# A third staging buffer for the start of the FFN weight quantisation pipeline, with the first weight and x-tile loads reordered

A Trainium2 kernel in raw Bass, reviewed for correctness before it was run.

## The reference

~~~python
import numpy as np
import jax
import jax.numpy as jnp
def _softmax(x, axis=-1):
    return jax.nn.softmax(x, axis=axis)
def _gelu(x):
    return jax.nn.gelu(x, approximate=True)
def _silu(x):
    return jax.nn.silu(x)
def _sigmoid(x):
    return jax.nn.sigmoid(x)
def _layernorm(x, axis=-1, eps=1e-05):
    m = jnp.mean(x, axis=axis, keepdims=True)
    v = jnp.var(x, axis=axis, keepdims=True)
    return (x - m) / jnp.sqrt(v + eps)
def _scatter_add(tgt, idx, src, axis=0):
    return tgt.at[idx].add(src)
def _segment_sum(src, seg, n):
    return jax.ops.segment_sum(src, seg, n)
kernel_name = 'mk_adaln_ffn_d2_seqx_r4_05a06f'
def setup_inputs(seed: int=0):
    np.random.seed(seed)
    _w = jnp.asarray
    def _rec_inputs():
        import jax
        import jax.numpy as jnp
        _rk = jax.random.key(seed)
        x = -0.000125 + 0.9999 * jax.random.normal(jax.random.fold_in(_rk, 1), (16, 256, 512), jnp.float32)
        _lenS = 256 - jax.random.randint(jax.random.fold_in(_rk, 7), (16,), 0, max(1, 256 // 4) + 1, jnp.int32)
        _lenS2 = 256 - jax.random.randint(jax.random.fold_in(_rk, 8), (16,), 0, max(1, 256 // 4) + 1, jnp.int32)
        cond_2048 = 7.82532e-05 + 0.0100527 * jax.random.normal(jax.random.fold_in(_rk, 11), (16, 512), jnp.float32)
        return (x, cond_2048)
    x, cond_2048 = _rec_inputs()
    def _L0_cond_setup():
        import jax, jax.numpy as jnp
        import numpy as np
        NUM_BLOCKS = 8
        NUM_LAYERS = 4
        EPS = 1e-06
        key = jax.random.key(seed)
        ks = jax.random.split(key, 6)
        B, S, H = (4, 1024, 512)
        inputs = jax.random.normal(ks[0], (B, S, H), dtype=jnp.float32)
        query_vectors = jax.random.normal(ks[1], (NUM_LAYERS, H), dtype=jnp.float32) * 0.01
        lim = float(np.sqrt(6.0 / (H + H)))
        Wk = jax.random.uniform(ks[2], (H, H), minval=-lim, maxval=lim, dtype=jnp.float32)
        Wo = jax.random.uniform(ks[3], (H, H), minval=-lim, maxval=lim, dtype=jnp.float32)
        rms_weight = jnp.ones((H,), dtype=jnp.float32)
        ln_gamma = jnp.ones((H,), dtype=jnp.float32)
        ln_beta = jnp.zeros((H,), dtype=jnp.float32)
        return {'inputs': inputs, 'layer_idx': 1, 'rms_weight': rms_weight, 'query_vectors': query_vectors, 'Wk': Wk, 'Wo': Wo, 'ln_gamma': ln_gamma, 'ln_beta': ln_beta}
    _L0_cond_all = _L0_cond_setup()
    _L0_cond_in = {k: v for k, v in _L0_cond_all.items() if k in ('rms_weight', 'Wk', 'Wo', 'ln_gamma', 'ln_beta')}
    del _L0_cond_all
    def _L0_ffn_setup():
        import jax, jax.numpy as jnp
        import numpy as np
        BLOCK = 32
        SCALE_EMAX = 127.0
        def _quantize_elem(x, ebits, mfrac, max_norm):
            ax = jnp.abs(x)
            priv = jnp.floor(jnp.log2(jnp.where(ax == 0, 1.0, ax)))
            min_exp = float(-2 ** (ebits - 1) + 2)
            priv = jnp.maximum(priv, min_exp)
            scale = jnp.exp2(priv - mfrac)
            q = jnp.round(x / scale) * scale
            return jnp.clip(q, -max_norm, max_norm)
        def _quantize_mx(x, ebits, mfrac, emax_elem, max_norm):
            shp = x.shape
            xb = x.reshape(shp[:-1] + (shp[-1] // BLOCK, BLOCK))
            amax = jnp.max(jnp.abs(xb), axis=-1, keepdims=True)
            sexp = jnp.floor(jnp.log2(jnp.where(amax == 0, 1.0, amax))) - emax_elem
            sexp = jnp.clip(sexp, -SCALE_EMAX, SCALE_EMAX)
            scale = jnp.exp2(sexp)
            q = _quantize_elem(xb / scale, ebits, mfrac, max_norm) * scale
            return q.reshape(shp)
        def _q_act(x):
            return _quantize_mx(x, 2, 3.0, 2.0, 7.5)
        def _q_w(w):
            return _quantize_mx(w, 2, 1.0, 2.0, 6.0)
        def _mx_linear(x, w):
            return jnp.einsum('bsh,oh->bso', _q_act(x), _q_w(w))
        key = jax.random.key(seed)
        k1, k2, k3, k4 = jax.random.split(key, 4)
        B, S, H, I = (1, 1024, 512, 2048)
        x = jax.random.normal(k1, (B, S, H), dtype=jnp.float32)
        w_gate = jax.random.normal(k2, (I, H), dtype=jnp.float32) * 0.02
        w_up = jax.random.normal(k3, (I, H), dtype=jnp.float32) * 0.02
        w_down = jax.random.normal(k4, (H, I), dtype=jnp.float32) * 0.02
        return {'x': x, 'w_gate': w_gate, 'w_up': w_up, 'w_down': w_down}
    _L0_ffn_all = _L0_ffn_setup()
    _L0_ffn_in = {k: v for k, v in _L0_ffn_all.items() if k in ('w_gate', 'w_up', 'w_down')}
    del _L0_ffn_all
    def _L1_cond_setup():
        import jax, jax.numpy as jnp
        import numpy as np
        B, T, D = (16, 128, 512)
        key = jax.random.key(seed)
        k0, k1, k2, k3 = jax.random.split(key, 4)
        scale = 1.0 / np.sqrt(D)
        return {'initial_state': jax.random.normal(k0, (B, D), jnp.float32), 'inputs': jax.random.normal(k1, (B, T, D), jnp.float32), 'W_ih': jax.random.normal(k2, (D, 3 * D), jnp.float32) * scale, 'W_hh': jax.random.normal(k3, (D, 3 * D), jnp.float32) * scale, 'b_ih': jnp.zeros((3 * D,), jnp.float32), 'b_hh': jnp.zeros((3 * D,), jnp.float32)}
    _L1_cond_all = _L1_cond_setup()
    _L1_cond_in = {k: v for k, v in _L1_cond_all.items() if k in ('W_ih', 'W_hh', 'b_ih', 'b_hh')}
    del _L1_cond_all
    def _L1_ffn_setup():
        import jax, jax.numpy as jnp
        import numpy as np
        D_IN = 512
        D_OUT = 512
        RANK = 16
        N_EXPERTS = 16
        MAX_EXPERTS = 32
        ROUTER_HID = 64
        TOPK = 2
        ALPHA = 1.0
        def _forward(x, W, bias, rw1, rb1, rw2, rb2, A, B, gates):
            lead = x.shape[:-1]
            x_flat = x.reshape(-1, D_IN)
            n = x_flat.shape[0]
            feat = jax.lax.stop_gradient(x_flat)
            h = jax.nn.silu(feat @ rw1.T + rb1)
            logits = (h @ rw2.T + rb2)[:, :N_EXPERTS] + gates[None, :]
            topv, topi = jax.lax.top_k(logits, TOPK)
            sm = jax.nn.softmax(topv, axis=-1)
            rows = jnp.arange(n)[:, None]
            coeff = jnp.zeros_like(logits).at[rows, topi].set(sm)
            base = x_flat @ W.T + bias
            xa = jnp.einsum('ni,eri->ner', x_flat, A)
            wxa = xa * coeff[:, :, None]
            delta = jnp.einsum('ner,eor->no', wxa, B)
            out = base + ALPHA * delta
            return out.reshape(*lead, D_OUT)
        key = jax.random.key(seed)
        ks = jax.random.split(key, 10)
        s = 0.02
        x = jax.random.normal(ks[0], (4, 1024, D_IN), dtype=jnp.float32)
        W = jax.random.normal(ks[1], (D_OUT, D_IN), dtype=jnp.float32) * s
        bias = jax.random.normal(ks[2], (D_OUT,), dtype=jnp.float32) * s
        rw1 = jax.random.normal(ks[3], (ROUTER_HID, D_IN), dtype=jnp.float32) * s
        rb1 = jnp.zeros((ROUTER_HID,), dtype=jnp.float32)
        rw2 = jax.random.normal(ks[4], (MAX_EXPERTS, ROUTER_HID), dtype=jnp.float32) * s
        rb2 = jnp.zeros((MAX_EXPERTS,), dtype=jnp.float32)
        A = jax.random.normal(ks[5], (N_EXPERTS, RANK, D_IN), dtype=jnp.float32) * s
        B = jax.random.normal(ks[6], (N_EXPERTS, D_OUT, RANK), dtype=jnp.float32) * s
        gates = jnp.ones((N_EXPERTS,), dtype=jnp.float32)
        return {'x': x, 'W': W, 'bias': bias, 'rw1': rw1, 'rb1': rb1, 'rw2': rw2, 'rb2': rb2, 'A': A, 'B': B, 'gates': gates}
    _L1_ffn_all = _L1_ffn_setup()
    _L1_ffn_in = {k: v for k, v in _L1_ffn_all.items() if k in ('W', 'bias', 'rw1', 'rb1', 'rw2', 'rb2', 'A', 'B', 'gates')}
    del _L1_ffn_all
    return {'x': x, 'cond_2048': cond_2048, 'L0_cond_rms_weight': _L0_cond_in['rms_weight'], 'L0_cond_Wk': _L0_cond_in['Wk'], 'L0_cond_Wo': _L0_cond_in['Wo'], 'L0_cond_ln_gamma': _L0_cond_in['ln_gamma'], 'L0_cond_ln_beta': _L0_cond_in['ln_beta'], 'L0_ffn_w_gate': _L0_ffn_in['w_gate'], 'L0_ffn_w_up': _L0_ffn_in['w_up'], 'L0_ffn_w_down': _L0_ffn_in['w_down'], 'L1_cond_W_ih': _L1_cond_in['W_ih'], 'L1_cond_W_hh': _L1_cond_in['W_hh'], 'L1_cond_b_ih': _L1_cond_in['b_ih'], 'L1_cond_b_hh': _L1_cond_in['b_hh'], 'L1_ffn_W': _L1_ffn_in['W'], 'L1_ffn_bias': _L1_ffn_in['bias'], 'L1_ffn_rw1': _L1_ffn_in['rw1'], 'L1_ffn_rb1': _L1_ffn_in['rb1'], 'L1_ffn_rw2': _L1_ffn_in['rw2'], 'L1_ffn_rb2': _L1_ffn_in['rb2'], 'L1_ffn_A': _L1_ffn_in['A'], 'L1_ffn_B': _L1_ffn_in['B'], 'L1_ffn_gates': _L1_ffn_in['gates']}
def reference(x, cond_2048, L0_cond_rms_weight, L0_cond_Wk, L0_cond_Wo, L0_cond_ln_gamma, L0_cond_ln_beta, L0_ffn_w_gate, L0_ffn_w_up, L0_ffn_w_down, L1_cond_W_ih, L1_cond_W_hh, L1_cond_b_ih, L1_cond_b_hh, L1_ffn_W, L1_ffn_bias, L1_ffn_rw1, L1_ffn_rb1, L1_ffn_rw2, L1_ffn_rb2, L1_ffn_A, L1_ffn_B, L1_ffn_gates):
    import jax
    import jax.numpy as jnp
    def _L0_cond_ref(inputs, layer_idx, rms_weight, query_vectors, Wk, Wo, ln_gamma, ln_beta):
        import jax, jax.numpy as jnp
        import numpy as np
        NUM_BLOCKS = 8
        NUM_LAYERS = 4
        EPS = 1e-06
        B, S, H = inputs.shape
        block_size = max(1, S // NUM_BLOCKS)
        n_blocks = S // block_size
        block_repr = inputs.reshape(B, n_blocks, block_size, H).sum(axis=2)
        keys = jnp.einsum('bnh,kh->bnk', block_repr, Wk)
        rms = jnp.sqrt(jnp.mean(keys * keys, axis=-1, keepdims=True) + EPS)
        keys = keys / rms * rms_weight
        q = query_vectors[layer_idx]
        scores = jnp.einsum('bnh,h->bn', keys, q)
        attn = jax.nn.softmax(scores, axis=-1)
        attended = jnp.einsum('bn,bnh->bh', attn, block_repr)
        attended = jnp.broadcast_to(attended[:, None, :], (B, S, H))
        proj = jnp.einsum('bsh,kh->bsk', attended, Wo)
        x = inputs + proj
        mu = jnp.mean(x, axis=-1, keepdims=True)
        var = jnp.mean((x - mu) ** 2, axis=-1, keepdims=True)
        out = (x - mu) / jnp.sqrt(var + EPS) * ln_gamma + ln_beta
        return out
    def _L0_ffn_ref(x, w_gate, w_up, w_down):
        import jax, jax.numpy as jnp
        import numpy as np
        BLOCK = 32
        SCALE_EMAX = 127.0
        def _quantize_elem(x, ebits, mfrac, max_norm):
            ax = jnp.abs(x)
            priv = jnp.floor(jnp.log2(jnp.where(ax == 0, 1.0, ax)))
            min_exp = float(-2 ** (ebits - 1) + 2)
            priv = jnp.maximum(priv, min_exp)
            scale = jnp.exp2(priv - mfrac)
            q = jnp.round(x / scale) * scale
            return jnp.clip(q, -max_norm, max_norm)
        def _quantize_mx(x, ebits, mfrac, emax_elem, max_norm):
            shp = x.shape
            xb = x.reshape(shp[:-1] + (shp[-1] // BLOCK, BLOCK))
            amax = jnp.max(jnp.abs(xb), axis=-1, keepdims=True)
            sexp = jnp.floor(jnp.log2(jnp.where(amax == 0, 1.0, amax))) - emax_elem
            sexp = jnp.clip(sexp, -SCALE_EMAX, SCALE_EMAX)
            scale = jnp.exp2(sexp)
            q = _quantize_elem(xb / scale, ebits, mfrac, max_norm) * scale
            return q.reshape(shp)
        def _q_act(x):
            return _quantize_mx(x, 2, 3.0, 2.0, 7.5)
        def _q_w(w):
            return _quantize_mx(w, 2, 1.0, 2.0, 6.0)
        def _mx_linear(x, w):
            return jnp.einsum('bsh,oh->bso', _q_act(x), _q_w(w))
        gate = _mx_linear(x, w_gate)
        up = _mx_linear(x, w_up)
        inter = jax.nn.silu(gate) * up
        return _mx_linear(inter, w_down)
    def _L1_cond_ref(initial_state, inputs, W_ih, W_hh, b_ih, b_hh):
        import jax, jax.numpy as jnp
        import numpy as np
        B, T, D = (16, 128, 512)
        def cell(h, x):
            gi = x @ W_ih + b_ih
            gh = h @ W_hh + b_hh
            i_r, i_z, i_n = jnp.split(gi, 3, axis=-1)
            h_r, h_z, h_n = jnp.split(gh, 3, axis=-1)
            r = jax.nn.sigmoid(i_r + h_r)
            z = jax.nn.sigmoid(i_z + h_z)
            n = jnp.tanh(i_n + r * h_n)
            h_new = (1.0 - z) * n + z * h
            return (h_new, h_new)
        xs = jnp.swapaxes(inputs, 0, 1)
        _, hs = jax.lax.scan(cell, initial_state, xs)
        return jnp.swapaxes(hs, 0, 1)
    def _L1_ffn_ref(x, W, bias, rw1, rb1, rw2, rb2, A, B, gates):
        import jax, jax.numpy as jnp
        import numpy as np
        D_IN = 512
        D_OUT = 512
        RANK = 16
        N_EXPERTS = 16
        MAX_EXPERTS = 32
        ROUTER_HID = 64
        TOPK = 2
        ALPHA = 1.0
        def _forward(x, W, bias, rw1, rb1, rw2, rb2, A, B, gates):
            lead = x.shape[:-1]
            x_flat = x.reshape(-1, D_IN)
            n = x_flat.shape[0]
            feat = jax.lax.stop_gradient(x_flat)
            h = jax.nn.silu(feat @ rw1.T + rb1)
            logits = (h @ rw2.T + rb2)[:, :N_EXPERTS] + gates[None, :]
            topv, topi = jax.lax.top_k(logits, TOPK)
            sm = jax.nn.softmax(topv, axis=-1)
            rows = jnp.arange(n)[:, None]
            coeff = jnp.zeros_like(logits).at[rows, topi].set(sm)
            base = x_flat @ W.T + bias
            xa = jnp.einsum('ni,eri->ner', x_flat, A)
            wxa = xa * coeff[:, :, None]
            delta = jnp.einsum('ner,eor->no', wxa, B)
            out = base + ALPHA * delta
            return out.reshape(*lead, D_OUT)
        return _forward(x, W, bias, rw1, rb1, rw2, rb2, A, B, gates)
    x = x + _L0_ffn_ref(_L0_cond_ref(x, 1, L0_cond_rms_weight, cond_2048, L0_cond_Wk, L0_cond_Wo, L0_cond_ln_gamma, L0_cond_ln_beta), L0_ffn_w_gate, L0_ffn_w_up, L0_ffn_w_down)
    x = x + _L1_ffn_ref(_L1_cond_ref(cond_2048, x, L1_cond_W_ih, L1_cond_W_hh, L1_cond_b_ih, L1_cond_b_hh), L1_ffn_W, L1_ffn_bias, L1_ffn_rw1, L1_ffn_rb1, L1_ffn_rw2, L1_ffn_rb2, L1_ffn_A, L1_ffn_B, L1_ffn_gates)
    return x
_drawn_inputs = setup_inputs
def setup_inputs(seed=0):
    import zlib
    import numpy as np
    out = dict(_drawn_inputs(seed))
    spreads = {'L0_cond_rms_weight': (1.0, 0.6),
     'L0_cond_ln_gamma': (1.0, 0.2),
     'L0_cond_ln_beta': (0.0, 0.473),
     'L1_cond_b_ih': (0.0, 0.28),
     'L1_cond_b_hh': (0.0, 0.479),
     'L1_ffn_rb1': (0.0, 0.8),
     'L1_ffn_rb2': (0.0, 0.8),
     'L1_ffn_gates': (1.0, 0.6)}
    factors = {'L1_ffn_bias': 2.912,
     'L1_ffn_rw1': 8.0,
     'L1_ffn_rw2': 8.0,
     'L1_ffn_A': 5.316,
     'L1_ffn_B': 5.317}
    for name, (base, spread) in spreads.items():
        noise = np.random.default_rng([zlib.crc32(name.encode()), seed]).standard_normal(out[name].shape)
        drawn = base * np.exp(spread * noise) if base else spread * noise
        out[name] = jnp.asarray(drawn.astype(out[name].dtype))
    for name, factor in factors.items():
        out[name] = (out[name] * factor).astype(out[name].dtype)
    return out
~~~

## The kernel before

This version passed the check below.

Parts that the change does not touch are left out, as marked.

~~~python
from contextlib import ExitStack
import concourse.bass as bass
from concourse import mybir
F32 = mybir.dt.float32
BF16 = mybir.dt.bfloat16
F16 = mybir.dt.float16
F8 = mybir.dt.float8e4
U32 = mybir.dt.uint32
U16 = mybir.dt.uint16
U8 = mybir.dt.uint8
ALU = mybir.AluOpType
ACT = mybir.ActivationFunctionType
AX_X = mybir.AxisListType.X
P = 128
B, T, D = 16, 256, 512
STEPS = P // B
TILES = T // STEPS
KD = D // P
FF = 2048
NF = FF // D
MXB = 32
GATES = 3 * D
HB = KD * B
GATE_R, GATE_Z, GATE_N = range(3)
EXPERTS, RANK, HID = 16, 16, 64
XA = EXPERTS * RANK
ROUTE = XA + HID
BLOCKS = P // B
XRING = 8
SUM_PARTS = 10
ATTENTION = 10
FIRST_HOP = SUM_PARTS - 1
FIRST_SLOT = FIRST_HOP + ATTENTION
PIECE = 1024
PIECES = 3 * FF * D // P // PIECE
EXP_MASK = 0x7F800000
EXP_MASK_HIGH = 0x7F80
TO_F8 = 2.0 ** -5
SHRUNK = 2.0 ** 4
W_GREW = 2.0
PART_PRODUCTS = ((0, 0), (0, 1), (1, 0))
TINY = 2.0 ** -120
ROUND_SLOPE = 80.0
ROUND_LEAST = 185.0
ROUND_UNIT = 2.0 ** 3
MOST_ROUND = (ROUND_UNIT * (255 + ROUND_LEAST)) ** 2
W_CLIP = 3.0
FILL_UPS = 10
AHEAD = 2
SCALED = 2.0 ** 13
LEAST = 2.0 ** -40
FILLS = 7
# ... lines 53 to 58 left out
def wait(engine, sem, value):
    if value > 0:
        engine.wait_ge(sem, value)
def blocked(ap):
    return ap.rearrange("p (n k) -> p n k", k=MXB)
def spread(ap):
    return ap.unsqueeze(2).broadcast_to([P, ap.shape[1], MXB])
def build(nc, x_steps, h0, ident, pick, block_mask, iota, rms_w, query, WkT, WoT, gamma, beta,
          ffn_w, W_ih, W_hh, b_ih, b_hh, WL, bias, rb1, rw2T, rb2, gates, BT, x1_dram, out):
    with ExitStack() as ctx:
        def sb(name, shape, dt=F32):
            return ctx.enter_context(nc.sbuf_tensor(name, shape, dt))
        def sem(name):
            return ctx.enter_context(nc.semaphore(name))
        def bank(name):
            return ctx.enter_context(nc.psum_tensor(name, [P, 512], F32))
        ps_wide = ctx.enter_context(nc.psum_tensor("ps_rn_turn", [P, 1024], F32))
# ... lines 76 to 92 left out
        S_W, S_H, S_WH, S_INV = (scale[:, i:i + 1] for i in range(4))
        scale_half = sb("scale_half", [P, 4])
        HALF_S_H, HALF_S_INV = scale_half[:, 1:2], scale_half[:, 3:4]
        scale_l = sb("scale_l", [P, 4])
        S_I, S_L, L_INV, S_WH_BY_I = (scale_l[:, i:i + 1] for i in range(4))
        scale_x = sb("scale_x", [P, 2])
        S_X, X_TO_WH = (scale_x[:, i:i + 1] for i in range(2))
# ... lines 100 to 113 left out
        f8, f8c = sb("f8", [P, D], F8), sb("f8c", [P, D], BF16)
        qf = sb("qf", [P, D], BF16)
        qfT = sb("qfT", [P, NF * KD, P], BF16)
        xres, x1 = sb("xres", [P, D]), sb("x1", [P, D])
        x1T = sb("x1T", [P, 2, KD, P], F16)
        row_max = sb("row_max", [P, 1])
        x_max, x_clamped, x_inverse = (sb(x, [1, 1]) for x in ("x_max", "x_clamped", "x_inverse"))
        x_row, ones_b = sb("x_row", [1, 2], BF16), sb("ones_b", [1, P], BF16)
        row_power = sb("row_power", [P, 1], BF16)
        gi = sb("gi", [P, 2 * 3 * STEPS * HB])
        h = sb("h", [P, HB])
        hx_first = sb("hx_first", [P, 2 * KD, B], F16)
        r_half, r_pre, z_half, z_pre = (sb(x, [P, HB]) for x in ("r_half", "r_pre", "z_half", "z_pre"))
        hn_half, hn, r_tanh, z_tanh = (sb(x, [P, HB]) for x in ("hn_half", "hn", "r_tanh", "z_tanh"))
        rn, n_pre, n, less_z, zh, zn = (sb(x, [P, HB]) for x in ("rn", "n_pre", "n", "less_z", "zh", "zn"))
        hT = [sb(f"hT{u}", [P, 2 * KD, P], F16) for u in range(2)]
        x1_in_bias, y = sb("x1_in_bias", [P, 2 * D]), sb("y", [P, D])
        x1_in, x1_bias = x1_in_bias[:, 0:D], x1_in_bias[:, D:2 * D]
        xa = sb("xa", [P, ROUTE])
        hid_pre, hid = sb("hid_pre", [P, HID]), sb("hid", [P, HID])
        hidT = sb("hidT", [HID, P])
        lg0, lg = sb("lg0", [P, EXPERTS]), sb("lg", [P, EXPERTS])
        top, top_at, at_f = sb("top", [P, 8]), sb("top_at", [P, 8], U32), sb("at_f", [P, 8])
        gap, gap_tanh, share = sb("gap", [P, 1]), sb("gap_tanh", [P, 1]), sb("share", [P, 2])
        c0, c1, coeff = (sb(x, [P, EXPERTS]) for x in ("c0", "c1", "coeff"))
        wxa = sb("wxa", [P, XA])
        wxaT = sb("wxaT", [P, XA // P, P])
        wst = [stage[:, 0:PIECE], sg_gs[:, 0:PIECE]]
        wih_staged = [x[:, u * GATES:(u + 1) * GATES] for x in (gi, stage) for u in range(2)]
        qfT_flat = qfT[:, :, :].rearrange("p k n -> p (k n)")
        wy = [gi[:, u * PIECE:(u + 1) * PIECE] for u in range(3)]
        w_abs = [stage[:, PIECE + u * PIECE // 4:PIECE + (u + 1) * PIECE // 4].bitcast(U8) for u in range(2)]
        w_round, round_least = ps_wide[:, :], sb("round_least", [P, 1])
        wqn = [qfT_flat[:, u * PIECE:(u + 1) * PIECE] for u in range(2)]
        wam, w_least = ps_gi[:, 0:MXB], ps_gi[:, MXB:2 * MXB]
        winv = [sb(f"winv{u}", [P, PIECE // MXB]) for u in range(2)]
        wsc = [sb(f"wsc{u}", [P, PIECE // MXB]) for u in range(4)]
        wih_flat = wih[:, 0:KD, :].rearrange("p k n -> p (k n)")
        whh_flat = whh[:, :, :, :].rearrange("p k u n -> p (k u n)").bitcast(F32)
        xtile = [wih_flat[:, u * D:(u + 1) * D] for u in range(XRING)]
        wk_sb = wih_flat[:, XRING * D:XRING * D + KD * D].rearrange("p (k n) -> p k n", k=KD)
        wo_sb = whh_flat[:, 0:KD * D].rearrange("p (k n) -> p k n", k=KD)
        br, brT, keys, qw, rw_b, q_b = (whh_flat[:, KD * D + i * D:KD * D + (i + 1) * D] for i in range(6))
        pick_sb = inter
        sq, kq = xs, xn
        attT = xg
        maskA, A = sb("maskA", [P, P]), sb("A", [P, P])
        ssq, dot, ms, rinv, score = (sb(x, [P, 1]) for x in ("ssq", "dot", "ms", "rinv", "score"))
        row = [sb(f"row{u}", [1, P])[:, :] for u in range(3)]
        rowm, rows_, rowr = sb("rowm", [1, B]), sb("rows_", [1, B]), sb("rowr", [1, B])
        acol = sb("acol", [P, 1])
        row_sums, most = sb("row_sums", [P, 3, KD]), sb("most", [P, 2])
        unused = x1_in_bias[:, :].bitcast(BF16)
        most_all, least, power, inverse = (sb(x, [1, 2]) for x in ("most_all", "least", "power", "inverse"))
        scale_row, scale_row_l, ones_row = sb("scale_row", [1, 4]), sb("scale_row_l", [1, 4]), sb("ones_row", [1, P])
        least_l, product = sb("least_l", [1, 2]), sb("product", [1, 2])
        first_consts, consts = sem("first_consts_loaded"), sem("consts_loaded")
        CONSTS, att_consts = 13, sem("attention_consts_loaded")
        xt_loaded = [sem(f"xtile_loaded{u}") for u in range(XRING)]
        wkwo_loaded, whh_loaded, wih_loaded, wl_loaded, bt_loaded = (
            sem(x) for x in ("wk_wo_loaded", "whh_loaded", "wih_loaded", "wl_loaded", "bt_loaded"))
        h0_loaded, filled = sem("h0_loaded"), sem("filled")
        most_dve, most_mm, scale_mm, scale_kept = (
            sem(x) for x in ("scale_steps", "maxima_in_rows", "scale_spread", "scale_kept"))
        whh_hi, whh_lo, wih_hi, wih_lo, wl_hi, wl_lo = (
            sem(x) for x in ("whh_high_part", "whh_low_part", "wih_high_part", "wih_low_part", "wl_high_part",
                             "wl_low_part"))
        x_small, x_row_ok, x_row_mm, x_scale_mm, x_scale_ok, x_hi = (
            sem(x) for x in ("x1_scale_steps", "x1_row_ready", "x1_maxima_in_row", "x1_scale_spread", "x1_scale_ready",
                             "x1T_high_part"))
        summed, summed_w = sem("tile_in_block_sums"), sem("weight_row_sums")
        at_pe, at_act, at_dve, at_pool = sem("att_pe"), sem("att_act"), sem("att_dve"), sem("att_pool")
        w_loaded = [sem(f"w_piece_loaded{u}") for u in range(2)]
        w_small, w_y, w_abs_ok = sem("w_scales"), sem("w_scaled"), sem("w_absolute")
        w_round_ok, w_added = sem("w_rounding_ready"), sem("w_rounding_added")
        w_q, w_out, w_mm, w_ev = sem("w_rounded"), sem("w_quantised"), sem("w_turned"), sem("w_kept")
        c_dve = sem("consts_computed")
        xin_loaded, xs_done, q_stat, ve_done, rstd_done = (
            sem(x) for x in ("xin_loaded", "xs_done", "q_stats", "q_var_eps", "q_rstd"))
        xn_done, xg_done, xb_done = sem("q_normed"), sem("q_times_gamma"), sem("q_plus_beta")
        q_small, q8_done, q8c_done, qx_done = sem("q_scales"), sem("q8_done"), sem("q8_clipped"), sem("qx_done")
        qx_turned = [sem(f"qx_turned{u}") for u in range(2)]
        gate_mm, up_mm, gs_done, inter_done = (
            sem(x) for x in ("gate_mm", "up_mm", "gate_silu", "inter_done"))
        f_small, f8_done, f8c_done, qf_done = sem("f_scales"), sem("f8_done"), sem("f8_clipped"), sem("qf_done")
        qf_turned, d_mm = [sem(f"qf_turned{n}") for n in range(NF)], sem("down_mm")
        xres_loaded, x1_done, x1_stored, x_mm, x_ev = (
            sem(x) for x in ("xres_loaded", "x1_done", "x1_stored", "x1_turned", "x1T_ready"))
        gi_mm, gi_ev = sem("gi_mm"), sem("gi_ready")
        rn_mm, z_mm, r_half_ok, z_half_ok, hn_half_ok, r_pre_ok, z_pre_ok, hn_ok = (
            sem(x) for x in ("rn_mm", "z_mm", "r_half", "z_half", "hn_half", "r_pre_ready", "z_pre_ready", "hn_ready"))
        r_ok, z_ok, rn_ok, n_pre_ok, n_ok, zh_ok, zn_ok, h_ok, hx_hi, hx_ok = (
            sem(x) for x in ("r_ready", "z_ready", "rn_ready", "n_pre_ready", "n_ready", "z_times_h_ready",
                             "z_less_one_times_n_ready", "h_ready", "h_high_part", "h_parts_ready"))
        x1in_loaded, x1b_done = sem("x1_in_loaded"), sem("x1_bias_ready")
        la_mm, xa_ok, hp_ok, hid_ok, hidT_mm, hidT_ok, lg_mm = (
            sem(x) for x in ("route_mm", "xa_ready", "hid_pre_ready", "hid_ready",
                             "hid_turned", "hidT_ready", "logits_mm"))
        l_small, gap_ok, share_ok, coeff_ok, wxa_ok, wxa_mm, wxaT_ok = (
            sem(x) for x in ("logit_steps", "gap_tanh_ready", "shares_ready", "coeff_ready", "wxa_ready",
                             "wxa_turned", "wxaT_ready"))
        base_mm, y_mm, y_ok, y_stored = sem("base_mm"), sem("y_mm"), sem("y_ready"), sem("y_stored")
        block = ctx.enter_context(nc.Block())
        def beside_piece(p):
            if p < PIECES - 1:
                return range(max(p - FIRST_SLOT, 0), max(p - FIRST_SLOT + 1, 0))
            return range(p - FIRST_SLOT, STEPS)
        def sums_upto(p):
            return 0 if p < 0 else min(TILES, XRING + p * (TILES - XRING) // (SUM_PARTS - 1))
        def over_tiles(slot):
            for c in range(-3, TILES + 1):
                for s in range(STEPS):
                    slot(c, s)
        TURNS = PIECES // 2
        def count_piece(turn, u, more=0):
            return turn * 2 + (u + more)
        def up_bank(i):
            return ps_z if i < FILL_UPS else ps_up
        def gi_gate(c, gate):
            at = (c % 2 * 3 + gate) * D
            part = gi[:, at:at + D]
            return part.rearrange("p (k n) -> p k n", k=KD)
        def hx(t):
            if t < 0:
                return hx_first[:, :, :]
            c, s = t // STEPS, t % STEPS
            return hT[c % 2][:, :, s * B:(s + 1) * B]
        def h_part(t, u):
            return hx(t)[:, u::2, :]
        def nothing(step):
            pass
        def stages(c):
            return tuple(0 <= c + d < TILES for d in (4, 3, 2, 1))
        def recurrent(c, s):
            r, b = divmod(c * STEPS + s + AHEAD, STEPS)
            return r, b, 0 <= r < TILES, 0 <= r - 1 < TILES
        @block.sync
        def _(sp):
            def piece(turn, u):
                wait(sp, w_y, count_piece(turn, u, -1))
                at = (turn * 2 + u) * P
                sp.dma_start(wst[u][:, :], ffn_w[at:at + P, :]).then_inc(w_loaded[u], 16)
            small = [(rw_b, rms_w.partition_broadcast(P)), (q_b, query.partition_broadcast(P)),
                     (maskA[:, :], block_mask), (iota_b[:, :], iota.partition_broadcast(P)),
                     (gamma_b[:, :], gamma.partition_broadcast(P)), (beta_b[:, :], beta.partition_broadcast(P)),
                     (bias_b[:, :], bias.partition_broadcast(P)), (b_i[:, :], b_ih), (b_h[:, :], b_hh),
                     (rb1_b[:, :], rb1.partition_broadcast(P)), (rb2_b[:, :], rb2[0:EXPERTS].partition_broadcast(P)),
                     (gates_b[:, :], gates.partition_broadcast(P)), (rw2_sb[:, :], rw2T)]
            assert len(small) == CONSTS
            def x_upto(p):
                return sums_upto(p - 1)
            def beside(p):
                for t in range(x_upto(p - 1), x_upto(p)):
                    wait(sp, summed, t - XRING + 1)
                    sp.dma_start(xtile[t % XRING], x_steps[t * P:(t + 1) * P, :]).then_inc(xt_loaded[t % XRING], 16)
                if p in (7, 8):
                    for dst, src in small[(p - 7) * 2:(p - 6) * 2]:
                        sp.dma_start(dst, src).then_inc(att_consts, 16)
                if 14 <= p < 19:
                    for dst, src in small[(p - 12) * 2:(p - 11) * 2]:
                        sp.dma_start(dst, src).then_inc(consts, 16)
                if p == SUM_PARTS + 1:
                    sp.dma_start(wk_sb, WkT).then_inc(wkwo_loaded, 16)
                if p == SUM_PARTS + 3:
                    sp.dma_start(wo_sb, WoT).then_inc(wkwo_loaded, 16)
                    sp.dma_start(h[:, :], h0).then_inc(h0_loaded, 16)
                    load_x_in(0)
                k = p - FIRST_HOP - 7
                if 0 <= k < KD:
                    sp.wait_ge(at_pe, 2)
                    sp.dma_start(wih[:, k, :], W_hh[:, k, :]).then_inc(whh_loaded, 16)
                for s in beside_piece(p):
                    slot(-4, s)
            def load_x1(l):
                wait(sp, x1b_done, count(l, 1))
                sp.wait_ge(x1_stored, count(l, 1, 1) * 16)
                sp.dma_start(x1_in[:, :], rows(x1_dram, l)).then_inc(x1in_loaded, 16)
            def store_y(l):
                sp.wait_ge(y_ok, count(l, 1, 1))
                sp.dma_start(rows(out, l), y[:, :]).then_inc(y_stored, 16)
            def loads(c):
                Q, F, E, I = stages(c)
# ... lines 296 to 301 left out
            def stores(c):
                Q, F, E, I = stages(c)
# ... lines 304 to 316 left out
            def turns(c, s):
                Q, F, E, I = stages(c)
# ... lines 319 to 352 left out
        def _(act):
            first = [(idf[:, :], ident), (pick_sb[:, 0:pick.shape[1]], pick)]
            for dst, src in first:
                act.dma_start(dst, src).then_inc(first_consts, 16)
            def keep_piece(turn, u):
                ps = (ps_up, ps_z)[u]
                act.wait_ge(w_mm, count_piece(turn, u, 1))
                nc.scalar.activation(wq[:, turn * 2 + u:turn * 2 + u + 1, :], ps[:, :].bitcast(BF16).unsqueeze(1),
                                     ACT.Copy).then_inc(w_ev, 1)
            def absolute(p):
                act.wait_ge(w_y, p + 1)
                wait(act, w_round_ok, p - 1)
                nc.scalar.activation(w_abs[p % 2], wy[p % 3], ACT.Abs, scale=ROUND_SLOPE).then_inc(w_abs_ok, 1)
            def summand(p):
                act.wait_ge(w_abs_ok, p + 1)
# ... lines 368 to 370 left out
                nc.scalar.activation(w_round, w_abs[p % 2], ACT.Square, bias=round_least[:, 0:1],
                                     scale=ROUND_UNIT).then_inc(w_round_ok, 1)
            def piece(turn, u):
                p = count_piece(turn, u)
                if p == 0:
                    absolute(0)
# ... lines 377 to 384 left out
                if p == PIECES - 1:
                    keep_piece(turn, u)
            def attention(step):
                if step == 0:
# ... lines 389 to 412 left out
            def weights(c, s):
# ... lines 414 to 421 left out
                if c in (-3, -2) and s == 2:
                    act.wait_ge(scale_mm, c + 4)
                    if c == -3:
                        nc.scalar.activation(scale_half[:, :], ps_route[:, 0:4], ACT.Copy, scale=0.5)
                    nc.scalar.activation((scale if c == -3 else scale_l)[:, :], ps_route[:, 0:4],
                                         ACT.Copy).then_inc(scale_kept, 1)
                if c == -3 and 3 <= s < 3 + KD:
# ... lines 429 to 481 left out
                                                    bias=b_i[:, g * KD + k:g * KD + k + 1], scale=X_TO_WH)
                    last.then_inc(gi_ev, 1)
            def slot(c, s):
                Q, F, E, I = stages(c)
                r, b, R, L = recurrent(c, s)
                if R:
                    t1 = r * STEPS + (b + 1)
                    act.wait_ge(r_pre_ok, t1)
                    nc.scalar.activation(r_tanh[:, :], r_pre[:, :], ACT.Tanh, scale=HALF_S_INV).then_inc(r_ok, 1)
                    act.wait_ge(z_pre_ok, t1)
                    nc.scalar.activation(z_tanh[:, :], z_pre[:, :], ACT.Tanh, scale=HALF_S_INV).then_inc(z_ok, 1)
                    act.wait_ge(n_pre_ok, t1)
                    nc.scalar.activation(n[:, :], n_pre[:, :], ACT.Tanh, scale=HALF_S_INV).then_inc(n_ok, 1)
                if c == 0:
                    weights(c, s)
                others(c, s, Q, F, E, I, r, b, L)
                if c in (-3, -2):
                    weights(c, s)
            for p in range(PIECES):
                piece(p // 2, p % 2)
                attention(p - FIRST_HOP)
                k = p - PIECES + KD + 1
                if 0 <= k < KD:
                    act.wait_ge(whh_loaded, 16 * KD)
                    absolute_sums(0, k, wih[:, k, :])
            over_tiles(slot)
        @block.vector
        def _(dve):
            v = nc.vector
            def scales(turn, u):
                k = count_piece(turn, u) * 4
                dve.wait_ge(w_loaded[u], (turn + 1) * 16)
                v.tensor_reduce(wam, blocked(wst[u][:, :]), AX_X, ALU.max,
                                apply_absolute_value=True).then_inc(w_small, 1)
                dve.wait_ge(w_small, k + 1)
                v.tensor_scalar(w_least, wam, TINY, None, ALU.max).then_inc(w_small, 1)
                dve.wait_ge(w_small, k + 2)
                v.tensor_scalar(winv[u][:, :].bitcast(U32), w_least.bitcast(U32), EXP_MASK, EXP_MASK,
                                ALU.bitwise_and, ALU.bitwise_xor).then_inc(w_small, 1)
                wait(dve, w_out, count_piece(turn, u, -3))
                v.tensor_scalar(wsc[count_piece(turn, u) % 4][:, :].bitcast(U32), w_least.bitcast(U32), EXP_MASK, None,
                                ALU.bitwise_and).then_inc(w_small, 1)
            def piece(turn, u):
                p = count_piece(turn, u)
                dve.wait_ge(w_round_ok, p + 1)
                v.scalar_tensor_tensor(wy[p % 3], wy[p % 3], -W_CLIP, w_round, ALU.max, ALU.add).then_inc(w_added, 1)
                dve.wait_ge(w_added, p + 1)
                v.scalar_tensor_tensor(wy[p % 3], wy[p % 3], MOST_ROUND + W_CLIP, w_round, ALU.min, ALU.subtract)\
                    .then_inc(w_q, 1)
                if p + 3 < PIECES:
                    scales((p + 3) // 2, (p + 3) % 2)
            def attention(step):
                if step == 0:
                    dve.wait_ge(att_consts, 64)
                    v.tensor_tensor(qw, rw_b, q_b, ALU.mult).then_inc(at_dve, 1)
                if step == 3:
                    dve.wait_ge(at_act, 3)
                    dve.wait_ge(at_dve, 1)
                    v.tensor_tensor(sq[:, :], keys, keys, ALU.mult).then_inc(at_dve, 1)
                    v.tensor_tensor(kq[:, :], keys, qw, ALU.mult).then_inc(at_dve, 1)
                    dve.wait_ge(at_dve, 2)
                    v.reduce_sum(ssq[:, :], sq[:, :], AX_X).then_inc(at_dve, 1)
                    dve.wait_ge(at_dve, 3)
                    v.reduce_sum(dot[:, :], kq[:, :], AX_X).then_inc(at_dve, 1)
                if step == 4:
                    dve.wait_ge(at_pool, 2)
                    dve.wait_ge(at_dve, 5)
                    v.tensor_tensor(score[:, :], dot[:, :], rinv[:, :], ALU.mult).then_inc(at_dve, 1)
                if step == 5:
                    scores = ps_base[0:1, 0:P]
                    dve.wait_ge(at_pe, 3)
                    v.reduce_max(rowm[:, :], scores.rearrange("p (n b) -> p b n", b=B), AX_X).then_inc(at_dve, 1)
                    dve.wait_ge(at_dve, 7)
                    v.tensor_tensor(row[0].rearrange("p (n b) -> p n b", b=B), scores.rearrange("p (n b) -> p n b", b=B),
                                    rowm[:, :].unsqueeze(1).broadcast_to([1, BLOCKS, B]), ALU.subtract)\
                        .then_inc(at_dve, 1)
                if step == 6:
                    dve.wait_ge(at_act, 4)
                    v.reduce_sum(rows_[:, :], row[1].rearrange("p (n b) -> p b n", b=B), AX_X).then_inc(at_dve, 1)
                    dve.wait_ge(at_dve, 9)
                    v.reciprocal(rowr[:, :], rows_[:, :]).then_inc(at_dve, 1)
# ... lines 563 to 568 left out
            def scales_in_row(s, at, floor, out):
                v.reduce_max(most_all[:, :], ps_route[0:1, 0:2 * P].rearrange("p (n k) -> p n k", k=P),
                             AX_X).then_inc(most_dve, 1)
                dve.wait_ge(most_dve, at + 1)
                v.tensor_scalar(power[:, :].bitcast(U32), most_all[:, :].bitcast(U32), EXP_MASK, None,
                                ALU.bitwise_and).then_inc(most_dve, 1)
                dve.wait_ge(most_dve, at + 2)
                dve.wait_ge(filled, FILLS)
                v.tensor_tensor(power[:, :], power[:, :], floor[:, :], ALU.max).then_inc(most_dve, 1)
                dve.wait_ge(most_dve, at + 3)
                v.reciprocal(inverse[:, :], power[:, :]).then_inc(most_dve, 1)
# ... lines 580 to 582 left out
            def input_weights(c, s):
                at = 9
                if (c, s) == (-2, 0):
                    dve.wait_ge(most_mm, 1)
                    dve.wait_ge(summed_w, 3 * KD)
                    for i in range(2):
                        v.reduce_max(most[:, i:i + 1], row_sums[:, i + 1, :], AX_X).then_inc(most_dve, 1)
                if (c, s) == (-2, 1):
                    dve.wait_ge(most_mm, 2)
# ... lines 592 to 611 left out
            def gru_weights(s):
                if s == 0:
                    dve.wait_ge(summed_w, KD)
                    v.reduce_max(most[:, 0:1], row_sums[:, 0, :], AX_X).then_inc(most_dve, 1)
                    dve.wait_ge(h0_loaded, 16)
                    v.tensor_reduce(most[:, 1:2], h[:, :], AX_X, ALU.max,
                                    apply_absolute_value=True).then_inc(most_dve, 1)
                if s == 1:
# ... lines 620 to 693 left out
            def mx_max(small, src, am):
                v.tensor_reduce(am[:, :], blocked(src[:, :]), AX_X, ALU.max,
                                apply_absolute_value=True).then_inc(small, 1)
            def mx_scales(small, k, am, am_least, power, inverse, used, used_n):
                dve.wait_ge(small, k + 1)
                v.tensor_scalar(am_least[:, :], am[:, :], TINY, None, ALU.max).then_inc(small, 1)
                dve.wait_ge(small, k + 2)
                v.tensor_scalar(inverse[:, :].bitcast(U32), am_least[:, :].bitcast(U32), EXP_MASK, EXP_MASK,
# ... lines 702 to 705 left out
            def to_f8(small, k, out8, src, inverse, done):
                dve.wait_ge(small, k + 3)
                v.scalar_tensor_tensor(blocked(out8[:, :]), blocked(src[:, :]), TO_F8, spread(inverse[:, :]), ALU.mult,
                                       ALU.mult, saturate=False).then_inc(done, 1)
            def clip(out, in8, ready, at, used, done):
                wait(dve, used, at)
                dve.wait_ge(ready, at + 1)
                v.tensor_scalar(out[:, :], in8[:, :], 7.5 / 64, -7.5 / 64, ALU.min, ALU.max).then_inc(done, 1)
            def ffn(c, s, place, F, E):
                f, e = c + 3, c + 2
                t, n, there = (f, (s - 2) // 2, F) if s >= 2 else (e, NF - 1, E)
                if s % 2 == 1:
                    t, n, there = (f, (s - 3) // 2, F) if s >= 3 else (e, NF - 1, E)
                at = count(t, NF, n)
                if s % 2 == 0 and there:
# ... lines 721 to 733 left out
            def others(c, s, place, Q, F, E, I, r, b, L):
# ... lines 735 to 747 left out
                if L and there == (4, 2):
                    dve.wait_ge(l_small, count(l, 6, 2))
                    v.max(top[:, :], lg[:, :]).then_inc(l_small, 1)
                if L and there == (5, 1):
                    dve.wait_ge(l_small, count(l, 6, 3))
# ... lines 753 to 771 left out
                if E and here == (5, 0):
                    dve.wait_ge(x1_done, count(e, 1, 1))
                    wait(dve, x_small, count(e, 6))
                    v.tensor_reduce(row_max[:, :], x1[:, :], AX_X, ALU.max, apply_absolute_value=True)\
                        .then_inc(x_small, 1)
                    dve.wait_ge(x_small, count(e, 6, 1))
                    v.tensor_scalar(row_power[:, :].bitcast(U16), row_max[:, :].bitcast(U16)[:, 1:2], EXP_MASK_HIGH, None,
                                    ALU.bitwise_and).then_inc(x_small, 1)
                if E and here == (6, 0):
                    dve.wait_ge(x_row_mm, count(e, 1, 1))
                    v.reduce_max(x_max[:, :], ps_x_row, AX_X).then_inc(x_small, 1)
                if E and here == (6, 2):
                    dve.wait_ge(x_small, count(e, 6, 3))
                    v.tensor_scalar(x_clamped[:, :], x_max[:, :], LEAST, None, ALU.max).then_inc(x_small, 1)
                if E and here == (7, 0):
                    dve.wait_ge(x_small, count(e, 6, 4))
# ... lines 788 to 824 left out
            def slot(c, s):
                Q, F, E, I = stages(c)
# ... lines 827 to 830 left out
                if R:
                    recur(r, b, beside)
                else:
                    beside(1)
                    beside(2)
# ... lines 836 to 842 left out
            v.tensor_copy(idb[:, :], idf[:, :]).then_inc(c_dve, 1)
            scales(0, 1)
            scales(1, 0)
            for p in range(PIECES):
                for s in beside_piece(p):
                    slot(-4, s)
                piece(p // 2, p % 2)
                attention(p - FIRST_HOP)
            over_tiles(slot)
        @block.gpsimd
        def _(pool):
            g = nc.gpsimd
            g.memset(minus_half[:, :], -0.5).then_inc(filled, 1)
            g.memset(least_l[:, :], LEAST).then_inc(filled, 1)
            g.memset(ones_row[:, :], 1.0).then_inc(filled, 1)
            g.memset(ones_b[:, :], 1.0).then_inc(filled, 1)
            g.memset(round_least[:, :], ROUND_UNIT * ROUND_LEAST).then_inc(filled, 1)
            g.memset(least[:, 0:1], LEAST).then_inc(filled, 1)
            g.memset(least[:, 1:2], 1.0).then_inc(filled, 1)
            def attention(step):
                if step != 4:
                    return
                pool.wait_ge(at_dve, 4)
                g.tensor_scalar(ms[:, :], ssq[:, :], 1.0 / D, 1e-6, ALU.mult, ALU.add).then_inc(at_pool, 1)
                pool.wait_ge(at_pool, 1)
                pool.wait_ge(filled, 1)
                g.tensor_tensor(rinv[:, :], ms[:, :], minus_half[:, :], ALU.pow).then_inc(at_pool, 1)
            def scale_piece(turn, u):
                p = count_piece(turn, u)
                wait(pool, w_out, p - 2)
                pool.wait_ge(w_small, (p + 1) * 4)
                g.tensor_tensor(blocked(wy[p % 3]), blocked(wst[u][:, :]), spread(winv[u][:, :]),
                                ALU.mult).then_inc(w_y, 1)
            def piece(turn, u):
                p = count_piece(turn, u)
                if p + 2 < PIECES:
                    scale_piece(turn + 1, u)
                attention(p - FIRST_HOP)
                for s in beside_piece(p):
                    slot(-4, s)
                pool.wait_ge(w_q, count_piece(turn, u, 1))
                wait(pool, w_mm, count_piece(turn, u, -1))
                g.tensor_tensor(blocked(wqn[u]), blocked(wy[p % 3]), spread(wsc[p % 4][:, :]),
                                ALU.mult).then_inc(w_out, 1)
            def slot(c, s):
                Q, F, E, I = stages(c)
                r, b, R, L = recurrent(c, s)
                q, f, e, l = c + 4, c + 3, c + 2, r - 1
                if Q and s == 0:
                    pool.wait_ge(xin_loaded, count(q, 16, 16))
                    wait(pool, xn_done, count(q, 1))
                    if c == -4:
                        pool.wait_ge(at_act, 7)
                    g.tensor_tensor(xs[:, :], xin[:, :], proj[:, :], ALU.add).then_inc(xs_done, 1)
                if s % 2 == 1:
                    t, n, there = (f, (s - 3) // 2, F) if s >= 3 else (e, NF - 1, E)
                    if there:
                        at = count(t, NF, n)
                        pool.wait_ge(f8c_done, at + 1)
                        wait(pool, qf_turned[(at - 1) % NF], (at + NF - 1) // NF * 16)
                        g.tensor_tensor(blocked(qf[:, :]), blocked(f8c[:, :]), spread(fe16[:, :]),
                                        ALU.mult).then_inc(qf_done, 1)
                if Q and s == 1:
# ... lines 906 to 933 left out
                if Q and s == 6:
                    pool.wait_ge(q8c_done, count(q, 1, 1))
                    wait(pool, qx_turned[(q - 1) % 2], (q + 1) // 2 * 16)
                    g.tensor_tensor(blocked(qx[:, :]), blocked(q8c[:, :]), spread(qe16[:, :]),
                                    ALU.mult).then_inc(qx_done, 1)
            scale_piece(0, 0)
# ... lines 940 to 944 left out
        def _(pe):
            mm, turn_ = nc.tensor.matmul, nc.tensor.transpose
            def block_sums(p):
                if p == 0:
                    pe.wait_ge(first_consts, 32)
                for t in range(sums_upto(p - 1), sums_upto(p)):
                    pe.wait_ge(xt_loaded[t % XRING], 16 * (t // XRING + 1))
                    first = (BLOCKS - 1 - t * BLOCKS // TILES) * B
                    mm(ps_down[:, :], pick_sb[:, first:first + P], xtile[t % XRING], start=t == 0,
                       stop=t == TILES - 1).then_inc(summed, 1)
            def piece(turn, u):
                ps = (ps_up, ps_z)[u]
                wait(pe, w_ev, count_piece(turn, u, -1))
                pe.wait_ge(w_out, count_piece(turn, u, 1))
                for m in range(PIECE // P):
                    last = turn_(ps[:, :].bitcast(BF16)[:, m * P:(m + 1) * P], wqn[u][:, m * P:(m + 1) * P], idb[:, :])
# ... lines 961 to 1006 left out
            def up(f, n):
                i = count(f, NF, n)
                if i < FILL_UPS:
                    wait(pe, inter_done, i)
                else:
                    pe.wait_ge(gs_done, i + 1)
                for k in range(KD):
# ... lines 1014 to 1097 left out
            def others(c, s, Q, F, E, I, r, b, R, L):
# ... lines 1099 to 1123 left out
                if L:
                    for k in (base_parts if R else base_parts_at_end).get(b, ()):
                        base(l, k)
            def state_products(t, ps, at, gate):
# ... lines 1128 to 1135 left out
            def weights_scales(c, s):
                at = 0 if c == -3 else 9
                if s == 0:
                    pe.wait_ge(most_dve, at + 2)
# ... lines 1140 to 1144 left out
                if s == 1:
                    pe.wait_ge(filled, FILLS)
                    pe.wait_ge(most_dve, 9 if c == -3 else 20)
                    mm(ps_route[:, 0:4], ones_row[:, :], (scale_row if c == -3 else scale_row_l)[:, :], start=True,
                       stop=True).then_inc(scale_mm, 1)
            def slot(c, s):
                Q, F, E, I = stages(c)
# ... lines 1152 to 1178 left out
def kernel(x, cond_2048, L0_cond_rms_weight, L0_cond_Wk, L0_cond_Wo, L0_cond_ln_gamma, L0_cond_ln_beta,
# ... lines 1180 to 1200 left out
    ins = dict(
# ... lines 1202 to 1205 left out
        WkT=chunks(arr(L0_cond_Wk).T), WoT=chunks(arr(L0_cond_Wo).T),
        gamma=arr(L0_cond_ln_gamma), beta=arr(L0_cond_ln_beta), ffn_w=ffn,
        W_ih=chunks(L1_cond_W_ih), W_hh=chunks(L1_cond_W_hh),
        b_ih=on_partitions(L1_cond_b_ih), b_hh=on_partitions(L1_cond_b_hh),
        WL=chunks(np.concatenate([arr(L1_ffn_W), arr(L1_ffn_A).reshape(XA, D), arr(L1_ffn_rw1)]).T),
# ... lines 1211 to 1214 left out
    for name, a in ins.items():
        a = np.ascontiguousarray(a)
        arrays[f"in_{name}"] = a
        args[name] = nc.dram_tensor(f"in_{name}", a.shape, mybir.dt.from_np(a.dtype), kind="ExternalInput").ap()
    x1_dram = nc.dram_tensor("x1_dram", (T * B, D), F32, kind="Internal").ap()
    out = nc.dram_tensor("out_rows", (T * B, D), F32, kind="ExternalOutput").ap()
# ... lines 1221 to 1224 left out
~~~

## The change

The FFN weights arrive in 24 pieces, each staged in SBUF, reduced to block scales on VectorE and scaled on GpSimd. The change stages piece 2 in `x1_in_bias`, which is idle that early, so that its load can go out at once instead of waiting for GpSimd to release the first staging buffer. It gives that load a semaphore of its own. The first x tiles are moved behind piece 2, so the weight pipeline fills sooner.

~~~diff
--- before.py
+++ after.py
@@ -141,8 +141,9 @@
         wst = [stage[:, 0:PIECE], sg_gs[:, 0:PIECE]]
         wih_staged = [x[:, u * GATES:(u + 1) * GATES] for x in (gi, stage) for u in range(2)]
         qfT_flat = qfT[:, :, :].rearrange("p k n -> p (k n)")
         wy = [gi[:, u * PIECE:(u + 1) * PIECE] for u in range(3)]
+        wst_third = x1_in_bias[:, :]
         w_abs = [stage[:, PIECE + u * PIECE // 4:PIECE + (u + 1) * PIECE // 4].bitcast(U8) for u in range(2)]
         w_round, round_least = ps_wide[:, :], sb("round_least", [P, 1])
         wqn = [qfT_flat[:, u * PIECE:(u + 1) * PIECE] for u in range(2)]
         wam, w_least = ps_gi[:, 0:MXB], ps_gi[:, MXB:2 * MXB]
@@ -183,8 +184,9 @@
                              "x1T_high_part"))
         summed, summed_w = sem("tile_in_block_sums"), sem("weight_row_sums")
         at_pe, at_act, at_dve, at_pool = sem("att_pe"), sem("att_act"), sem("att_dve"), sem("att_pool")
         w_loaded = [sem(f"w_piece_loaded{u}") for u in range(2)]
+        w_third_loaded = sem("w_third_piece_loaded")
         w_small, w_y, w_abs_ok = sem("w_scales"), sem("w_scaled"), sem("w_absolute")
         w_round_ok, w_added = sem("w_rounding_ready"), sem("w_rounding_added")
         w_q, w_out, w_mm, w_ev = sem("w_rounded"), sem("w_quantised"), sem("w_turned"), sem("w_kept")
         c_dve = sem("consts_computed")
@@ -226,8 +228,14 @@
                     slot(c, s)
         TURNS = PIECES // 2
         def count_piece(turn, u, more=0):
             return turn * 2 + (u + more)
+        def staged(p):
+            return wst_third if p == 2 else wst[p % 2]
+        def piece_loaded(p):
+            if p == 2:
+                return w_third_loaded, 16
+            return w_loaded[p % 2], (p // 2 + (1 if p < 2 or p % 2 else 0)) * 16
         def up_bank(i):
             return ps_z if i < FILL_UPS else ps_up
         def gi_gate(c, gate):
             at = (c % 2 * 3 + gate) * D
@@ -249,20 +257,21 @@
             return r, b, 0 <= r < TILES, 0 <= r - 1 < TILES
         @block.sync
         def _(sp):
             def piece(turn, u):
-                wait(sp, w_y, count_piece(turn, u, -1))
-                at = (turn * 2 + u) * P
-                sp.dma_start(wst[u][:, :], ffn_w[at:at + P, :]).then_inc(w_loaded[u], 16)
+                p = count_piece(turn, u)
+                if p > 2:
+                    sp.wait_ge(w_y, p - 1)
+                sp.dma_start(staged(p), ffn_w[p * P:(p + 1) * P, :]).then_inc(piece_loaded(p)[0], 16)
             small = [(rw_b, rms_w.partition_broadcast(P)), (q_b, query.partition_broadcast(P)),
                      (maskA[:, :], block_mask), (iota_b[:, :], iota.partition_broadcast(P)),
                      (gamma_b[:, :], gamma.partition_broadcast(P)), (beta_b[:, :], beta.partition_broadcast(P)),
                      (bias_b[:, :], bias.partition_broadcast(P)), (b_i[:, :], b_ih), (b_h[:, :], b_hh),
                      (rb1_b[:, :], rb1.partition_broadcast(P)), (rb2_b[:, :], rb2[0:EXPERTS].partition_broadcast(P)),
                      (gates_b[:, :], gates.partition_broadcast(P)), (rw2_sb[:, :], rw2T)]
             assert len(small) == CONSTS
             def x_upto(p):
-                return sums_upto(p - 1)
+                return sums_upto(p - 1) if p > 1 else 0
             def beside(p):
                 for t in range(x_upto(p - 1), x_upto(p)):
                     wait(sp, summed, t - XRING + 1)
                     sp.dma_start(xtile[t % XRING], x_steps[t * P:(t + 1) * P, :]).then_inc(xt_loaded[t % XRING], 16)
@@ -509,10 +518,10 @@
         def _(dve):
             v = nc.vector
             def scales(turn, u):
                 k = count_piece(turn, u) * 4
-                dve.wait_ge(w_loaded[u], (turn + 1) * 16)
-                v.tensor_reduce(wam, blocked(wst[u][:, :]), AX_X, ALU.max,
+                dve.wait_ge(*piece_loaded(k // 4))
+                v.tensor_reduce(wam, blocked(staged(k // 4)), AX_X, ALU.max,
                                 apply_absolute_value=True).then_inc(w_small, 1)
                 dve.wait_ge(w_small, k + 1)
                 v.tensor_scalar(w_least, wam, TINY, None, ALU.max).then_inc(w_small, 1)
                 dve.wait_ge(w_small, k + 2)
@@ -870,9 +879,9 @@
             def scale_piece(turn, u):
                 p = count_piece(turn, u)
                 wait(pool, w_out, p - 2)
                 pool.wait_ge(w_small, (p + 1) * 4)
-                g.tensor_tensor(blocked(wy[p % 3]), blocked(wst[u][:, :]), spread(winv[u][:, :]),
+                g.tensor_tensor(blocked(wy[p % 3]), blocked(staged(p)), spread(winv[u][:, :]),
                                 ALU.mult).then_inc(w_y, 1)
             def piece(turn, u):
                 p = count_piece(turn, u)
                 if p + 2 < PIECES:
~~~

## The check

The check is the build for the chip, then a run in the instruction-level simulator with its race detector on. The run must end, and the outputs must be finite and agree with the reference within bounds. The ways it can end:

A. it passes
B. a data race: two accesses to the same memory (SBUF, PSUM or DRAM) that nothing orders, a PSUM bank conflict among them
C. a semaphore race: a wait that different increments can meet, or an increment or clear that is not ordered with a wait and can change what the wait sees
D. deadlock or hang: instructions wait on each other for ever, whether the build finds the cycle, the simulator stops, or the run times out
E. NaN or inf turns up in an output or on the way
F. wrong values: finite, but they differ from the reference by more than the check allows
G. a read of memory that was never written or still holds another tile's data, or an access out of bounds
H. the build refuses the kernel: no space, an operand or instruction that the hardware rules do not allow, or a check of the builder such as low-precision accumulation
I. the chip stops the program with an error

## The review, before the run

**Load counts.** `w_loaded[0]` now serves pieces 0, 4, 6, and so on. `piece_loaded` gives 16 for p=0, 2*16=32 for p=4 and 48 for p=6, which matches the second and third increments. `w_loaded[1]` serves pieces 1, 3, 5 with 16, 32, 48. `w_third_loaded` gets one increment of 16 and one wait. Piece 3 is issued after `w_y` >= 2 and piece 4 after `w_y` >= 3, so no two loads on one semaphore are in flight together. Safe.

**Staging buffers.** Piece 3 overwrites `wst[1]` after piece 1 was scaled, and piece 4 overwrites `wst[0]` after piece 0 was scaled. VectorE's read precedes GpSimd's through `pool.wait_ge(w_small, (p + 1) * 4)`. Safe.

**`x1_in_bias` as third buffer.** It is [128, 1024] F32, exactly one `PIECE`. Its alias `unused` appears to be the dump for `absolute_sums`, whose visible call starts at p = 19. By then ScalarE has waited for `w_y` far past 3. `load_x1` comes later still. Safe.

**x tiles.** `x_upto(1)` is now 0 and `x_upto(2)` is 10, so tiles 0 to 9 are issued at p=2. Tiles 8 and 9 wait for `summed` >= 1 and 2, which need tiles 0 and 1, issued just before. Piece 2 no longer waits, so no new cycle appears. Ring semaphores keep their separation through `summed`.

**Semaphore budget.** One more on roughly 124, under the 256 on the core, of which some are reserved.

**`wsc`, `wy`, `wam`.** `wsc` has four buffers, `wy` three, and pieces 0 to 2 use distinct ones. `wam` and `w_least` are written and read by VectorE alone, with waits on `w_small`. Safe.

**`winv`, the least trusted place.** It still has two buffers: `winv = [... for u in range(2)]`. Pieces 0 and 2 both use `winv[0]`. VectorE writes it in `scales`, and GpSimd reads it in `scale_piece` through `spread(winv[u][:, :])`.

`scales` contains no wait for GpSimd to have finished with `winv[u]`. Its only waits are the piece's load, its own `w_small`, and `wait(dve, w_out, count_piece(turn, u, -3))`. That last one comes after the `winv` write, and for piece 2 its value is -1, so nothing is emitted.

Before the change the order came indirectly. SP's load of piece 2 waited for `w_y` >= 1, meaning GpSimd had finished `scale_piece(0, 0)`, and VectorE waited for that load. The staging wait therefore also protected `winv[0]`.

With `if p > 2:` SP waits for nothing before loading piece 2. At start VectorE visibly runs `scales(0, 1)` and `scales(1, 0)` back to back. The second overwrites `winv[0]` once `w_third_loaded` and its own `w_small` allow. GpSimd's read for piece 0 waits only for `w_small` >= 4 and signals `w_y`, which VectorE does not wait for here. So the read of piece 0's inverse scales and the write of piece 2's are unordered.

In time they are close. A two-input GpSimd op over 1024 elements takes about 2.6*1024/1.2 GHz = 2.2 us. VectorE needs two 1024-element reductions, about 1.1 us each at 1x, plus small ops. The values may survive in one schedule, but nothing guarantees it. A late GpSimd would scale piece 0 with piece 2's exponents.

Later pieces are still covered. Piece 3 (`winv[1]`) waits through its load for `w_y` >= 2, and piece 4 (`winv[0]`) for `w_y` >= 3. Only piece 2 lost its order. The left-out lines before `v.tensor_copy(idb[:, :], idf[:, :])` would have to hold a wait on `w_y` to close it, and the old code had no need of one.

A third `winv` indexed by `p % 3`, or a VectorE wait for `w_y` >= p - 1 before the `winv` write, would repair it.

**Numerics.** Arithmetic is unchanged.

Chances: A 6%, B 88%, C 1%, D 2%, E 0.5%, F 1.5%, G 0.5%, H 0.5%, I 0%.
Forecast: B

## The result

The version failed with a data race.

~~~text
RaceCondition: Single-core race (core 0)
WRITE(winv0) without proper synchronization with prior op READ(winv0) which is Pool instruction #13, but this WRITE is only synchronized with Pool instructions through #4.
Prior Instruction I-15688 :  PL TensorTensor wait:S[w_scales]>=4 out=[dt.float32@gi_set:[[3072, 128], [1, 1024]]] in=[dt.float32@stage_set:[[3072, 128], [1, 1024]], dt.float32@winv0_set:[[32, 128], [1, 32], [0, 32]]] op=AluOpType.mult  update:S[w_scaled]++1
Current Instruction I-4282 : DVE TensorScalarPtr wait:S[w_scales]>=10 out=[dt.uint32@winv0_set:[[32, 128], [1, 32]]] in=[dt.uint32@ps_gi_set+32:[[512, 128], [1, 32]], 2139095040, 2139095040] op0=AluOpType.bitwise_and reverse0=False op1=AluOpType.bitwise_xor reverse1=False apply_transpose=False is_tensor_scalar_addr=False is_scalar_tensor_tensor=False is_tensor_tensor_scan=False negate_second_output=False  update:S[w_scales]++1
~~~

## The repair

A later version passed the same check. Against the failing version:

~~~diff
--- before.py
+++ after.py
@@ -519,18 +519,19 @@
             v = nc.vector
             def scales(turn, u):
                 k = count_piece(turn, u) * 4
                 dve.wait_ge(*piece_loaded(k // 4))
                 v.tensor_reduce(wam, blocked(staged(k // 4)), AX_X, ALU.max,
                                 apply_absolute_value=True).then_inc(w_small, 1)
                 dve.wait_ge(w_small, k + 1)
                 v.tensor_scalar(w_least, wam, TINY, None, ALU.max).then_inc(w_small, 1)
                 dve.wait_ge(w_small, k + 2)
+                wait(dve, w_y, k // 4 - 1)
                 v.tensor_scalar(winv[u][:, :].bitcast(U32), w_least.bitcast(U32), EXP_MASK, EXP_MASK,
                                 ALU.bitwise_and, ALU.bitwise_xor).then_inc(w_small, 1)
                 wait(dve, w_out, count_piece(turn, u, -3))
                 v.tensor_scalar(wsc[count_piece(turn, u) % 4][:, :].bitcast(U32), w_least.bitcast(U32), EXP_MASK, None,
                                 ALU.bitwise_and).then_inc(w_small, 1)
             def piece(turn, u):
                 p = count_piece(turn, u)
                 dve.wait_ge(w_round_ok, p + 1)
                 v.scalar_tensor_tensor(wy[p % 3], wy[p % 3], -W_CLIP, w_round, ALU.max, ALU.add).then_inc(w_added, 1)
~~~

## Why

**The fault.** `winv` has two buffers (`for u in range(2)`), so pieces 0 and 2 share `winv[0]`. VectorE writes it in `scales`. GpSimd reads it in `scale_piece` as `spread(winv[u][:, :])` and signals the end of that read on `w_y`.

Nothing in `scales` waited for that read directly. In the earlier version the order came through the load of the staging buffer:

- GpSimd finished `scale_piece(0, 0)` and raised `w_y` to 1.
- SP waited in `wait(sp, w_y, count_piece(turn, u, -1))`, which for piece 2 asks for `w_y` >= 1, and only then loaded piece 2.
- VectorE waited for that load on `w_loaded[0]`, and so also for GpSimd.

That wait plainly guards `wst[0]`. It also kept `winv[0]` safe, without saying so.

The change gives piece 2 its own staging buffer, `wst_third`, so SP may load it with no wait: `if p > 2:` skips `w_y` for p = 2. VectorE now waits for `w_third_loaded`, which says nothing about GpSimd. The later `wait(dve, w_out, count_piece(turn, u, -3))` has value -1 for piece 2 and emits nothing. It also stands after the `winv` write.

**The message, by number.** For piece 2, k = 2 * 4 = 8. The `winv` write follows `dve.wait_ge(w_small, k + 2)`, which is the printed `wait:S[w_scales]>=10`. The write to `winv0` with `bitwise_and` and `bitwise_xor` is therefore piece 2's.

The prior read has `wait:S[w_scales]>=4`. That is `(p + 1) * 4` with p = 0, and its operands are the first 1024 columns of `stage` and `gi`, that is `wst[0]` and `wy[0]`. It is piece 0's scaling. The tool says that the write is ordered with Pool instructions only through #4, while the read is #13.

Pieces from 3 on keep the old order. SP's `sp.wait_ge(w_y, p - 1)` asks for 2 at piece 3 and 3 at piece 4, exactly the previous use of the same `winv` buffer.

**The repair.** One line does it: `wait(dve, w_y, k // 4 - 1)` before the `winv` write. For piece 2 it asks for `w_y` >= 1. GpSimd scales the pieces in order and increments `w_y` once for each, so that value means piece 0's read is complete. For pieces 0 and 1 the values are -1 and 0, and `wait` emits nothing. From piece 3 on it repeats what the load already implies.

This is a cure: the read now happens before the write by a semaphore on the reading instruction. It brings no cycle, because `scale_piece(0, 0)` needs only `w_small` >= 4, which piece 0's own scales supply. The wait stands after the reduction, so piece 2's early load and its maximum can still run ahead. No other line differs, and the x-tile reordering and `piece_loaded` have no part in the fault.

**Not settled.** The runs do not show whether the values would have come out wrong, since the detector stopped first. Nor do they show which wait orders VectorE with Pool instruction #4, or what the early load gains in time.

## On a chip

It can do harm on a chip: the engines run independently, and the architecture page of the Trainium skill calls unsynchronised access to the same memory a real hazard. If GpSimd lags, part of piece 0 is scaled with piece 2's exponents while `wsc[0]` still holds piece 0's, so blocks whose exponents differ come out wrong, and nothing in the code reports it. This rests on that page and the code; no chip run is shown, and whether the bad order occurs depends on timing.

## The review in hindsight

The review was right in letter, buffer, piece and engine pair. The deciding step was to ask what the removed wait had protected besides its own buffer: "The staging wait therefore also protected `winv[0]`." It then worked out each wait left in `scales` for piece 2, found `w_out` at -1 and placed after the write, and showed that pieces 3 and 4 stay covered.

Its second suggested fix, "a VectorE wait for `w_y` >= p - 1 before the `winv` write", is the line that the later version added. It also said that a wait in the left-out start of the VectorE program could have closed the gap; the tool message shows that none did.

## What to carry to other kernels

When a buffer gets an extra copy and a wait is dropped for it, list every other buffer that the dropped wait ordered through the chain behind it. Companions of the same pipeline step, here the inverse block scales in `winv` beside the staged weights, may still have the old count and rely on that wait. Give each reused buffer waits of its own on the last reader of every engine that reads it, and check them at the first trips, where a formula such as `p - 3` falls to zero or below and emits nothing.
